# A change to a kernel

A Trainium2 kernel in Tile for eight cores. Each change is traced through the code before it is run; then its result is given, and at the end why.

## The inputs

From the reference program:

~~~python
kernel_name = 'mk_seq_postln_d1_jaxref_r8_549e9b'
_drawn_inputs = setup_float32
def setup_float32(seed: int=0):
    np.random.seed(seed)
    _w = jnp.asarray
    def _L0_attn_setup():
        import jax, jax.numpy as jnp
        import numpy as np
        HEAD_NUM = 16
        NEG_BIG = 1000000.0
        key = jax.random.key(0)
        ks = jax.random.split(key, 5)
        E = 128
        B, S = (1, 512)
        x = jax.random.normal(ks[0], (B, S, E), dtype=jnp.float32)
        W1 = jax.random.normal(ks[1], (E, 3 * E), dtype=jnp.float32) * (1.0 / np.sqrt(E))
        b1 = jax.random.normal(ks[2], (3 * E,), dtype=jnp.float32) * 0.02
        Wp = jax.random.normal(ks[3], (E, E), dtype=jnp.float32) * (1.0 / np.sqrt(E))
        bp = jax.random.normal(ks[4], (E,), dtype=jnp.float32) * 0.02
        return {'x': x, 'W1': W1, 'b1': b1, 'Wp': Wp, 'bp': bp}
    _L0_attn_in = _L0_attn_setup()
    def _L0_ffn_setup():
        import jax, jax.numpy as jnp
        import numpy as np
        DIM = 128
        def _reference_tuple_inner(x, W_r, W_k, W_v, mu_r, mu_k):
            B, T, C = x.shape
            x_prev = jnp.concatenate([jnp.zeros((B, 1, C), x.dtype), x[:, :-1, :]], axis=1)
            xr = mu_r * x + (1.0 - mu_r) * x_prev
            xk = mu_k * x + (1.0 - mu_k) * x_prev
            r = jax.nn.sigmoid(jnp.einsum('btc,dc->btd', xr, W_r))
            k = jnp.einsum('btc,dc->btd', xk, W_k)
            k_act = jnp.square(jax.nn.relu(k))
            out = r * jnp.einsum('btc,dc->btd', k_act, W_v)
            new_state = x[:, -1, :]
            return (out, new_state)
        key = jax.random.key(0)
        ks = jax.random.split(key, 6)
        B, T, C = (8, 256, DIM)
        x = jax.random.normal(ks[0], (B, T, C), dtype=jnp.float32)
        s = 1.0 / np.sqrt(C)
        W_r = jax.random.uniform(ks[1], (C, C), jnp.float32, -s, s)
        W_k = jax.random.uniform(ks[2], (C, C), jnp.float32, -s, s)
        W_v = jax.random.uniform(ks[3], (C, C), jnp.float32, -s, s)
        mu_r = jax.random.uniform(ks[4], (C,), jnp.float32)
        mu_k = jax.random.uniform(ks[5], (C,), jnp.float32)
        return {'x': x, 'W_r': W_r, 'W_k': W_k, 'W_v': W_v, 'mu_r': mu_r, 'mu_k': mu_k}
    _L0_ffn_in = _L0_ffn_setup()
    _d = {'L0_attn_x': _L0_attn_in['x'], 'L0_attn_W1': _L0_attn_in['W1'], 'L0_attn_b1': _L0_attn_in['b1'], 'L0_attn_Wp': _L0_attn_in['Wp'], 'L0_attn_bp': _L0_attn_in['bp'], 'L0_ffn_W_r': _L0_ffn_in['W_r'], 'L0_ffn_W_k': _L0_ffn_in['W_k'], 'L0_ffn_W_v': _L0_ffn_in['W_v'], 'L0_ffn_mu_r': _L0_ffn_in['mu_r'], 'L0_ffn_mu_k': _L0_ffn_in['mu_k']}
    _x0 = _d['L0_attn_x']
    _d['L0_attn_x'] = jax.random.normal(jax.random.fold_in(jax.random.key(0), 1), (16, 512, 128), dtype=_x0.dtype)
    del _x0
    return _d
def setup_float32(seed=0):
    import zlib
    import numpy as np
    out = dict(_drawn_inputs(seed))
    spreads = {}
    factors = {'L0_attn_b1': 3.065, 'L0_attn_bp': 2.784, 'L0_ffn_W_r': 3.182, 'L0_ffn_mu_r': 6.298}
    for name, (base, spread) in spreads.items():
        noise = np.random.default_rng([zlib.crc32(name.encode()), seed]).standard_normal(out[name].shape)
        drawn = base * np.exp(spread * noise) if base else spread * noise
        out[name] = jnp.asarray(drawn.astype(out[name].dtype))
    for name, factor in factors.items():
        out[name] = (out[name] * factor).astype(out[name].dtype)
    return out
def setup_inputs():
    return {k: jnp.asarray(v).astype(jnp.bfloat16) for k, v in setup_float32(0).items()}
~~~

## The kernel

This version passes the check below.

~~~python
import concourse.bass as bass
from concourse import mybir
BF = mybir.dt.bfloat16
F32 = mybir.dt.float32
ALU = mybir.AluOpType
ACT = mybir.ActivationFunctionType
PSUM = bass.MemoryType.PSUM
def input_shard_spec():
    return {"L0_attn_x": (("core_a", "core_b", "hbm"), None, None)}
def kernel(tc, ins, outs):
    nc = tc.nc
    x, W1, b1 = ins["L0_attn_x"], ins["L0_attn_W1"], ins["L0_attn_b1"]
    Wp, bp = ins["L0_attn_Wp"], ins["L0_attn_bp"]
    W_r, W_k, W_v = ins["L0_ffn_W_r"], ins["L0_ffn_W_k"], ins["L0_ffn_W_v"]
    mu_r, mu_k = ins["L0_ffn_mu_r"], ins["L0_ffn_mu_k"]
    out = outs[0]
    out_v = out[:, :, :].rearrange("(r b) (t p two) f -> b t p r (two f)", b=2, p=64, two=2)
    B, T, NB, H = 2, 512, 4, 16
    E = mybir.EngineType
    ENG = {E.PE, E.Activation, E.DVE, E.Pool}
    SAFE = 60.0
    CLAMP = 6.25
    SCALE = float(8.0 ** -0.5)
    EPS = 1e-5
    with (
        tc.tile_pool(name="const", bufs=1) as cp,
        tc.tile_pool(name="work", bufs=3) as wp,
        tc.tile_pool(name="probs", bufs=20) as prp,
        tc.tile_pool(name="ps_s", bufs=2, space=PSUM) as ps_s,
        tc.tile_pool(name="ps_pv", bufs=2, space=PSUM) as ps_pv,
        tc.tile_pool(name="ps_t", bufs=2, space=PSUM) as ps_t,
    ):
        x_tok = cp.tile([128, NB, B, 128], BF, name="x_tok")
        xv = x[:, :, :].rearrange("b (t p) e -> t p b e", p=128)
        w1 = cp.tile([128, H, 3, 8], BF, name="w1")
        bias_b = [cp.tile([128, 1], BF, name=f"bias_b{k}") for k in range(2)]
        nc.sync.dma_start(out=x_tok[:, 0], in_=xv[0])
        nc.scalar.dma_start(out=w1[:].rearrange("p h s d -> p (h s d)"), in_=W1[:, :])
        b1v = b1.rearrange("(h s d) -> s h d", s=3, d=8)
        bias_row = cp.tile([1, H, 8], BF, name="bias_row")
        nc.sync.dma_start(out=bias_row[:], in_=b1v[0].unsqueeze(0))
        for t in range(1, NB):
            nc.sync.dma_start(out=x_tok[:, t], in_=xv[t])
            if t == 1:
                nc.sync.dma_start(out=bias_b[0][:], in_=b1v[0].unsqueeze(2))
        nc.sync.dma_start(out=bias_b[1][:], in_=b1v[2].unsqueeze(2))
        wp_sb = cp.tile([128, 128], BF, name="wp_sb")
        nc.sync.dma_start(out=wp_sb[:], in_=Wp[:, :])
        bp_row = cp.tile([1, 128], BF, name="bp_row")
        nc.sync.dma_start(out=bp_row[:], in_=bp[None, :])
        wf_raw = cp.tile([128, 3, 128], BF, name="wf_raw")
        for k, w in enumerate((W_r, W_k, W_v)):
            nc.sync.dma_start(out=wf_raw[:, k], in_=w[:, :])
        mu_col = cp.tile([128, 2], BF, name="mu_col")
        nc.sync.dma_start(out=mu_col[:, 0:1], in_=mu_r[:, None])
        nc.sync.dma_start(out=mu_col[:, 1:2], in_=mu_k[:, None])
        every = [cp.tile([64, 8, 2 if k < 3 else 1, 2, 128], BF, name=f"ev{k}") for k in range(5)]
        if True:
            with tc.manual_schedule(engines=ENG):
                one = cp.tile([128, 1], BF, name="one")
                nc.vector.memset(one[:], 1.0)
                ones = one[:].broadcast_to([128, 128])
                half = cp.tile([128, 1], BF, name="half")
                nc.vector.memset(half[:], -0.5)
                warm = cp.tile([1, 1], F32, name="warm")
                nc.scalar.activation(warm[:], one[0:1, :], ACT.Exp)
                ident = cp.tile([128, 128], BF, name="ident")
                nc.vector.memset(ident[:], 1.0)
                nc.gpsimd.affine_select(ident[:], ident[:], pattern=[[-1, 128]], compare_op=ALU.is_equal,
                                        fill=0.0, base=0, channel_multiplier=1)
                hb = cp.tile([128, 16], BF, name="hb")
                nc.vector.memset(hb[:], 1.0)
                hm = cp.tile([128, 4], F32, name="hm")
                nc.gpsimd.affine_select(hb[:], hb[:], pattern=[[-8, 16]], compare_op=ALU.is_ge,
                                        fill=0.0, base=0, channel_multiplier=1)
                nc.gpsimd.affine_select(hb[:], hb[:], pattern=[[8, 16]], compare_op=ALU.is_ge,
                                        fill=0.0, base=7, channel_multiplier=-1)
                nc.vector.tensor_reduce(out=hm[:], in_=hb[:].rearrange("p (g i) -> p i g", i=4),
                                        axis=mybir.AxisListType.X, op=ALU.add)
                hm8 = cp.tile([128, 8], F32, name="hm8")
                nc.vector.tensor_reduce(out=hm8[:], in_=hb[:].rearrange("p (g i) -> p i g", i=8),
                                        axis=mybir.AxisListType.X, op=ALU.add)
                hm4 = cp.tile([128, 4, 128], BF, name="hm4")
                nc.gpsimd.tensor_copy(hm4[:], hm[:].unsqueeze(2).broadcast_to([128, 4, 128]))
                hbf = cp.tile([128, 16], F32, name="hbf")
                mx = cp.tile([128, 2, B, 3], F32, name="mx")
                sfl = cp.tile([128, 2], F32, name="sfl")
                flag = cp.tile([128, 1], F32, name="flag")
                junk = cp.tile([128, 32], BF, name="junk")
                nhalf = cp.tile([128, 2], F32, name="nhalf")
                nc.vector.memset(nhalf[:], -0.5)
                xT = cp.tile([128, B, T], BF, name="xT")
                qd = cp.tile([128, B, T], BF, name="qd")
                kT = cp.tile([128, B, T], BF, name="kT")
                q4 = cp.tile([128, B, 4, 128], BF, name="q4")
                q8 = cp.tile([128, B, 8, 128], BF, name="q8")
                qz = cp.tile([128, B, NB, H, 128], BF, name="qz")
                vt = cp.tile([128, B, NB, H, 9], BF, name="vt")
                x1T = cp.tile([128, B, T + 2], BF, name="x1T")
                hx = cp.tile([128, 16, 128], BF, name="hx")
                hx8 = cp.tile([128, 8, 128], BF, name="hx8")
                bpz = cp.tile([128, 128], BF, name="bpz")
                mu_f = cp.tile([128, 2, 2], F32, name="mu_f")
                wmix = cp.tile([128, 2, 2, 128], BF, name="wmix")
                wv_t = cp.tile([128, 128], BF, name="wv_t")
                wqk = cp.tile([128, 2, 128], BF, name="wqk")
                tasks = []
                st = {}
                def task(eng, cost, deps, fn, prio, at=0, acquire=None, uses=(), wait=60):
                    k = len(tasks)
                    tasks.append(dict(eng=eng, cost=cost, deps=[d for d in deps if d is not None], fn=fn, prio=prio,
                                      at=at, acquire=acquire, uses=list(uses), wait=wait))
                    return k
                PE, AC, DV, PO, ALL = "PE", "AC", "DV", "PO", "ALL"
                HOP = {(PE, PE): 0, (PE, AC): 195, (PE, DV): 195, (DV, DV): 127, (DV, PE): 170, (DV, AC): 140,
                       (DV, PO): 155, (PO, DV): 75, (PO, PE): 125, (PO, PO): 75, (AC, PE): 130, (AC, PO): 175,
                       (AC, DV): 140, (AC, AC): 130, (PO, AC): 100, (PE, PO): 195}
                def arrange(bufs):
                    users = {}
                    for k, t in enumerate(tasks):
                        for key in t["uses"]:
                            users.setdefault(key, []).append(k)
                    end, free, rings, order = {}, {PE: 0, AC: 0, DV: 0, PO: 0, "FLAG": 0}, {r: [] for r in bufs}, []
                    engines = [PE, AC, DV, PO]
                    left = set(range(len(tasks)))
                    def start_of(k):
                        t = tasks[k]
                        if any(d not in end for d in t["deps"]):
                            return None
                        on = [] if t["eng"] == ALL else [t["eng"]]
                        s = max([t["at"]] + [free[e] for e in on] +
                                [end[d] + HOP.get((tasks[d]["eng"], t["eng"]), 0) for d in t["deps"]])
                        if t["acquire"]:
                            ring = rings[t["acquire"][0]]
                            if len(ring) >= bufs[t["acquire"][0]]:
                                for u in users[ring[-bufs[t["acquire"][0]]]]:
                                    if u not in end:
                                        return None
                                    s = max(s, end[u] + (20 if tasks[u]["eng"] == AC else 170))
                        return s
                    def run(s, k):
                        t = tasks[k]
                        if t["acquire"]:
                            rings[t["acquire"][0]].append(t["acquire"][1])
                        end[k] = free[t["eng"]] = s + t["cost"]
                        order.append(k)
                        left.remove(k)
                    while left:
                        ready = [(start_of(k), k) for k in left]
                        ready = [(s, k) for s, k in ready if s is not None]
                        first = min(s for s, _ in ready)
                        s, k = min(((s, k) for s, k in ready if s <= first + tasks[k]["wait"]), key=lambda v: (tasks[v[1]]["prio"], v[1]))
                        t = tasks[k]
                        if t["eng"] == ALL:
                            end[k] = s
                            for e, cost in t["cost"].items():
                                free[e] = max(free[e], s) + cost
                            order.append(k)
                            left.remove(k)
                        else:
                            run(s, k)
                    return order
                slots = [(b, qb, kb, gp) for qb in range(NB) for b in range(B)
                         for kb in [qb] + list(range(qb)) for gp in range(2)]
                first_slot = {}
                gate = {k for k, (b, qb, kb, gp) in enumerate(slots) if (b, qb) == (0, 1)}
                for k, (b, qb, kb, gp) in enumerate(slots):
                    first_slot.setdefault((b, qb), k)
                def warm_up(out, n):
                    nc.tensor.matmul(out[:, 0:n], ones, half[:].broadcast_to([128, n]), start=True, stop=True)
                def warm_up0():
                    if "gps" in st:
                        return
                    if "warm" not in st:
                        st["warm"] = ps_pv.tile([128, 512], F32, name="pv", tag="pv")
                    warm_up(st["warm"], 128)
                for k in range(24):
                    task(PE, 107, [], warm_up0, 1000, at=2060 + 108 * k,
                         acquire=None if k else ("pv", "warm"), uses=[] if k else ["warm"])
                t_hx8 = task(PO, 1000, [], lambda: nc.gpsimd.tensor_copy(
                    hx8[:], hm8[:].unsqueeze(2).broadcast_to([128, 8, 128])), -50, at=2800)
                def consts2():
                    nc.gpsimd.memset(vt[:, :, :, :, 8:9], 1.0)
                    nc.gpsimd.memset(x1T[:, :, 0:2], 0.0)
                    nc.gpsimd.memset(bpz[:], 0.0)
                t_c2 = task(PO, 750, [t_hx8], consts2, -50)
                t_hx = task(PO, 1830, [t_c2], lambda: nc.gpsimd.tensor_copy(
                    hx[:], hb[:].unsqueeze(2).broadcast_to([128, 16, 128])), -50)
                def wqk_regroup():
                    nc.vector.tensor_copy(wqk[:].rearrange("p s (h d) -> p s h d", d=8),
                                          w1[:, :, 0:2, :].rearrange("p h s d -> p s h d"))
                T_K, T_Q, T_V, T_QD = {}, {}, {}, {}
                V_MM = []
                A_X = mybir.AxisListType.X
                def prep(t, nt, b0, n, arrive, x_on, x_pr, pr, v_pr, x_after=(), qk_after=()):
                    lo, hi, m = t * 128, (t + nt) * 128, n * nt
                    bs = slice(b0, b0 + n)
                    xs, qs, ks = xT[:, bs, lo:hi], qd[:, bs, lo:hi], kT[:, bs, lo:hi]
                    key = ("prep", t, b0)
                    copy = {AC: nc.scalar.copy, DV: nc.vector.tensor_copy}
                    def tr():
                        ps = st[key, "x"] = ps_t.tile([128, 8, 128], BF, name="ps_x", tag="t")
                        for b in range(n):
                            for i in range(nt):
                                nc.tensor.transpose(ps[:, b * nt + i], x_tok[:, t + i, b0 + b], ident[:])
                    a = task(PE, 107 * m, [], tr, x_pr, at=arrive, acquire=("t", (key, "x")))
                    a = task(x_on, 65 + 66 * m + (60 if x_on == AC else 0), [a] + list(x_after), lambda: copy[x_on](
                        xs, st[key, "x"][:, 0:m].rearrange("p (b t) c -> p b (t c)", b=n)), x_pr, uses=[(key, "x")])
                    w = st.get("wqk")
                    if w is None:
                        w = st["wqk"] = task(DV, 150, [a], wqk_regroup, pr, at=3000)
                    two = m == 4
                    def mm(name, parts):
                        if t:
                            st[key, name] = ps_t.tile([128, 512], F32, name="ps_qk", tag="t")
                        ps = st[key, name]
                        for j, i in enumerate(parts):
                            nc.tensor.matmul(ps[:, j * 256:j * 256 + m * 128], wqk[:, i], xs,
                                             start=t > 0 or i == 1, stop=True)
                    def bias_mm():
                        st[key, "q"] = (ps_pv.tile([128, 512], F32, name="pv", tag="pv") if b0 else
                                        ps_t.tile([128, 512], F32, name="ps_qk", tag="t"))
                        nc.tensor.matmul(st[key, "q"][:, 0:128], bias_row[:].rearrange("p h d -> p (h d)"), one[0:1, :].broadcast_to([1, 128]),
                                         start=True, stop=False)
                    def got(i):
                        name, o = ("q", 0) if i == 0 else ("k", 0) if two else ("q", 256)
                        return st[key, name][:, o:o + m * 128].rearrange("p (b t) -> p b t", b=n)
                    bias = None
                    if t == 0:
                        bias = task(PE, 107, [], bias_mm, pr, at=arrive + 350, acquire=("pv" if b0 else "t", (key, "q")))
                    mq = mk = task(PE, 100 * m + 100 * m * (not two) + 110 * (t == 0), [a, w, bias],
                                   lambda: mm("q", [0] if two else [0, 1]), pr, acquire=("t", (key, "q")) if t else None)
                    if two:
                        mk = task(PE, 100 * m, [a, w], lambda: mm("k", [1]), pr, acquire=("t", (key, "k")))
                    def evac(i, dst):
                        if t == 0:
                            nc.vector.tensor_scalar(dst, got(i), CLAMP, -CLAMP, op0=ALU.min, op1=ALU.max)
                        elif i == 0:
                            nc.vector.tensor_scalar(dst, got(i), bias_b[0][:], None, op0=ALU.add)
                        else:
                            nc.vector.tensor_copy(dst, got(i))
                    q = task(DV, 90 + 133 * m, [mq] + list(qk_after), lambda: evac(0, qs), pr, uses=[(key, "q")])
                    k = task(DV, 65 + 133 * m, [mk] + list(qk_after), lambda: evac(1, ks), pr, uses=[(key, "k" if two else "q")])
                    for b in range(b0, b0 + n):
                        for i in range(t, t + nt):
                            T_K[b, i], T_QD[b, i] = k, q
                    def vmm():
                        ps = st[key, "v"] = ps_t.tile([128, B, 2, H, 8], F32, name="ps_v", tag="t")
                        for b in range(n):
                            for i in range(nt):
                                nc.tensor.matmul(ps[:, b, i], xT[:, b0 + b, lo + i * 128:lo + i * 128 + 128],
                                                 w1[:, :, 2, :], start=True, stop=True)
                    V_MM.append((key, t, nt, b0, n, vmm, a, v_pr))
                def prep_v(key, t, nt, b0, n, vmm, a, v_pr, v_after):
                    m = n * nt
                    bs = slice(b0, b0 + n)
                    v = task(PE, 100 * m, [a] + list(v_after), vmm, v_pr, acquire=("t", (key, "v")))
                    v = task(DV, 65 + 133 * m, [v, t_c2], lambda: nc.vector.tensor_copy(
                        vt[:, bs, t:t + nt, :, 0:8], st[key, "v"][:, 0:n, 0:nt]), v_pr, uses=[(key, "v")])
                    for b in range(b0, b0 + n):
                        for i in range(t, t + nt):
                            T_V[b, i] = v
                def spread(t, b, pr, deps=()):
                    blk = slice(t * 128, t * 128 + 128)
                    n, dst, mask_, on, cost = {0: (4, q4[:, b], hm4, None, 335), 1: (8, q8[:, b], hx8, t_hx8, 602)}.get(
                        t, (16, qz[:, b, t], hx, t_hx, 1135))
                    T_Q[b, t] = task(DV, cost, [T_QD[b, t], on] + list(deps), lambda: nc.vector.tensor_tensor(
                        dst, qd[:, b, blk].unsqueeze(1).broadcast_to([128, n, 128]), mask_[:], ALU.mult), pr)
                def col_max(t, nt, pr, then=None):
                    def reds():
                        for i, src in enumerate((qd, kT)):
                            nc.vector.tensor_reduce(out=mx[:, i, :, min(t, 2)], in_=src[:, :, t * 128:(t + nt) * 128],
                                                    axis=A_X, op=ALU.max, apply_absolute_value=True)
                        if then:
                            then()
                    return task(DV, 130 + 534 * nt + (400 if then else 0), [d[b, t] for d in (T_QD, T_K) for b in range(B)],
                                reds, pr)
                def bound(dst, m):
                    for b in range(B):
                        nc.tensor.matmul(dst[:, 16 * b:16 * b + 16], m[:, b:b + 1].broadcast_to([128, 128]), hb[:],
                                         start=True, stop=True)
                prep(0, 1, 0, 1, 2500, DV, -20, -20, -5)
                spread(0, 0, -19.9)
                prep(0, 1, 1, 1, 2900, DV, -19, -19, -5)
                spread(0, 1, -18)
                prep(1, 1, 0, 2, 4000, AC, -17, -17, -3)
                def h1():
                    R = st["g", 0] = dict(k=cp.tile([128, B], F32, name="h_k"), p=cp.tile([128, B], BF, name="h_p"))
                    nc.vector.tensor_tensor(R["k"][:], mx[:, 1, :, 0], mx[:, 1, :, 1], ALU.max)
                    nc.vector.tensor_tensor(R["p"][:], mx[:, 0, :, 1], R["k"][:], ALU.mult)
                c0 = col_max(0, 1, -16)
                c1 = col_max(1, 1, -15, h1)
                tasks[c1]["deps"].append(c0)
                spread(1, 0, -13.8, [c1])
                for v in V_MM:
                    prep_v(*v, [c1])
                prep(2, 2, 0, 2, 5500, DV, -13, -10, 9, [T_Q[0, 1]], [T_Q[0, 1]])
                e = c1
                def h2():
                    st["gps"] = ps_pv.tile([128, 512], F32, name="pv", tag="pv")
                    bound(st["gps"], st["g", 0]["p"])
                e = task(PE, 60, [e], h2, -13.9, acquire=("pv", "g"))
                def h3():
                    nc.vector.tensor_scalar(junk[:], st["gps"][:, 0:32], SAFE / SCALE, None, op0=ALU.is_le, op1=ALU.min,
                                            accum_out=sfl[:, 0:1])
                    nc.vector.tensor_scalar(sfl[:, 1:2], sfl[:, 0:1], SCALE, None, op0=ALU.mult)
                    nc.vector.tensor_scalar(qd[:, 1, 128:256], qd[:, 1, 128:256], sfl[:, 0:1], None, op0=ALU.mult)
                t_safe = task(DV, 520, [e], h3, -13.9, uses=["g"], wait=400)
                spread(1, 1, -12, [t_safe])
                def g0():
                    d = cp.tile([128, 2, B], F32, name="g_d")
                    nc.vector.tensor_scalar(d[:], mx[:, :, :, 0], CLAMP, 1e6, op0=ALU.is_ge, op1=ALU.mult)
                    nc.vector.tensor_tensor(mx[:, :, :, 0], mx[:, :, :, 0], d[:], ALU.add)
                t_d = task(DV, 270, [t_safe], g0, -11.9)
                def g1():
                    R = st["g", 3] = dict(m=cp.tile([128, 2, B], F32, name="g_m"), p=cp.tile([128, B], BF, name="g_p"))
                    nc.vector.tensor_reduce(out=R["m"][:], in_=mx[:], axis=mybir.AxisListType.X, op=ALU.max)
                    nc.vector.tensor_tensor(R["p"][:], R["m"][:, 0], R["m"][:, 1], ALU.mult)
                t_g = col_max(2, 2, -9, g1)
                tasks[t_g]["deps"] += [t_d, T_Q[1, 1]]
                def g2():
                    ps = st["gf"] = ps_t.tile([128, 512], F32, name="ps_g", tag="t")
                    bound(ps, st["g", 3]["p"])
                t_g = task(PE, 60, [t_g], g2, -20, acquire=("t", "gf"))
                t_g = task(DV, 170, [t_g], lambda: nc.vector.tensor_scalar(
                    junk[:], st["gf"][:, 0:32], SAFE / SCALE, None, op0=ALU.is_gt, op1=ALU.max, accum_out=flag[:]), -20, uses=["gf"], wait=400)
                for t in (2, 3):
                    for b in range(B):
                        spread(t, b, first_slot[b, t] - 20, [t_g])
                prep_v(*V_MM[-1], [t_g])
                t_flag = task("FLAG", 400, [t_g], lambda: None, -20)
                t_if = task(ALL, {PE: 1000, AC: 450, DV: 600, PO: 1200}, [t_flag], None, -20)
                def bpmm():
                    ps = st["bp"] = ps_t.tile([128, 512], F32, name="ps_bp", tag="t")
                    nc.tensor.matmul(ps[0:1, 0:128], bias_b[1][:], wp_sb[:], start=True, stop=False)
                    nc.tensor.matmul(ps[0:1, 0:128], one[0:1, :], bp_row[:], start=False, stop=True)
                t_bp = task(PE, 400, [t_if], bpmm, 10, acquire=("t", "bp"))
                t_bp = task(DV, 198, [t_bp, t_c2], lambda: nc.vector.tensor_copy(bpz[0:1], st["bp"][0:1, 0:128]), 10,
                            uses=["bp"])
                def mus():
                    nc.vector.tensor_copy(mu_f[:, :, 0], mu_col[:])
                    nc.vector.tensor_scalar(mu_f[:, :, 1], mu_col[:], -1.0, 1.0, op0=ALU.mult, op1=ALU.add)
                t_mu = task(DV, 140, [], mus, 12, at=22000)
                def wtr():
                    ps = st["w"] = ps_t.tile([128, 8, 128], BF, name="ps_w", tag="t")
                    for k in range(3):
                        nc.tensor.transpose(ps[:, k], wf_raw[:, k], ident[:])
                t_w = task(PE, 250, [t_if], wtr, 12, acquire=("t", "w"))
                T_W = []
                for k in range(2):
                    for c in range(2):
                        T_W.append(task(DV, 192, [t_w, t_mu], lambda k=k, c=c: nc.vector.tensor_scalar(
                            wmix[:, k, c], st["w"][:, k], mu_f[:, k, c:c + 1], None, op0=ALU.mult), 12, uses=["w"]))
                T_W.append(task(DV, 131, [t_w], lambda: nc.vector.tensor_scalar(
                    wv_t[:], st["w"][:, 2], 0.5, None, op0=ALU.mult), 12, uses=["w"]))
                live_s, live_p, live_pv = {}, {}, {}
                def shift(k):
                    s = st["s", k] = live_s[k] = ps_s.tile([128, 2, 512], F32, name="s", tag="s")
                    for gg in range(2):
                        nc.tensor.matmul(s[:, gg], ones, half[:].broadcast_to([128, 512]), start=True, stop=False)
                def scores(k):
                    b, qb, kb, gp = slots[k]
                    if qb:
                        st["s", k] = live_s[k] = ps_s.tile([128, 2, 512], F32, name="s", tag="s")
                    s = st["s", k]
                    kk = kT[:, b, kb * 128:kb * 128 + 128]
                    if qb == 1:
                        warm_up(s[:, 1], 512)
                    for gg in range(2):
                        g = 2 * gp + gg
                        if qb == 0:
                            r = slice(32 * g, 32 * g + 32)
                            nc.tensor.matmul(s[:, gg], kk[r], q4[r, b], start=False, stop=True)
                        elif qb == 1:
                            r = slice(64 * gg, 64 * gg + 64)
                            nc.tensor.matmul(s[:, gg], kk[r], q8[r, b, 4 * gp:4 * gp + 4], start=True, stop=True)
                        else:
                            nc.tensor.matmul(s[:, gg], kk, qz[:, b, qb, 4 * g:4 * g + 4], start=True, stop=True)
                def expo(k):
                    live_s.pop(k)
                    p = st["p", k] = live_p[k] = prp.tile([128, 8, 128], BF, name="p", tag="p")
                    nc.scalar.activation(p[:], st["s", k][:], ACT.Exp, scale=sfl[:, 1:2] if k in gate else SCALE)
                def mask(k):
                    p = st["p", k]
                    nc.gpsimd.affine_select(p[:], p[:], pattern=[[0, 8], [1, 128]], compare_op=ALU.is_ge,
                                            fill=0.0, base=0, channel_multiplier=-1)
                def pvmm(k):
                    b, qb, kb, gp = slots[k]
                    b0 = b if qb == NB - 1 else 0
                    start = kb == qb and gp == 0 and b == b0
                    if start:
                        st["pv", b0, qb] = live_pv[b0, qb] = ps_pv.tile([128, 512], F32, name="pv", tag="pv")[
                            :, 0:288].rearrange("p (b h d) -> p b h d", b=B, d=9)
                    live_p.pop(k)
                    pv, p = st["pv", b0, qb], st["p", k]
                    last = gp == 1 and kb == (qb - 1 if qb else 0)
                    for i in range(8):
                        h = 8 * (i // 4) + 4 * gp + i % 4 if qb == 1 else 8 * gp + i
                        nc.tensor.matmul(pv[:, b, h], p[:, i], vt[:, b, kb, h], start=start and i == 0,
                                         stop=last, skip_group_check=True)
                def tail(last_pv, b0, n, qb, pr):
                    bs = slice(b0, b0 + n)
                    key = ("tail", b0, qb)
                    R = {}
                    def new(name, shape, dt, **kw):
                        R[name] = wp.tile(shape, dt, name=name, tag=name, **kw)
                        return R[name]
                    def new_ps(name, shape, dt):
                        R[name] = ps_t.tile(shape, dt, name="ps_" + name, tag="t")
                        return R[name]
                    pv = lambda: st["pv", b0, qb][:, bs]
                    t = task(DV, 65 + 100 * n, [last_pv, t_if], lambda: nc.vector.reciprocal(
                        new("rec", [128, n, H], F32)[:], pv()[:, :, :, 8]), pr, uses=[("pv", b0, qb)])
                    t = task(DV, 69 + 133 * n, [t], lambda: nc.vector.tensor_tensor(
                        new("a", [128, n, H, 8], BF)[:], pv()[:, :, :, 0:8],
                        R["rec"][:].unsqueeze(3).broadcast_to([128, n, H, 8]), ALU.mult), pr, uses=[("pv", b0, qb)])
                    def tr_a():
                        ps = new_ps("aT", [128, 8, 128], BF)
                        for b in range(n):
                            nc.tensor.transpose(ps[:, b], R["a"][:, b].rearrange("p h d -> p (h d)"), ident[:])
                    t = task(PE, 70 * n, [t], tr_a, pr, acquire=("t", (key, 1)))
                    def ev_a():
                        ps = R["aT"]
                        nc.vector.tensor_copy(new("aTs", [128, n, 128], BF)[:], ps[:, 0:n])
                    t = task(DV, 65 + 67 * n, [t], ev_a, pr, uses=[(key, 1)])
                    def proj():
                        ps = new_ps("1", [128, 4, 128], F32)
                        for b in range(n):
                            nc.tensor.matmul(ps[:, b], xT[:, b0 + b, qb * 128:(qb + 1) * 128], ident[:], start=True, stop=False)
                            nc.tensor.matmul(ps[:, b], ones, bpz[:], start=False, stop=False)
                            nc.tensor.matmul(ps[:, b], R["aTs"][:, b], wp_sb[:], start=False, stop=True)
                    t = task(PE, 200 * n, [t, t_bp], proj, pr, acquire=("t", (key, 2)))
                    def ln(t, src, tag, uses):
                        ends = []
                        for b in range(n):
                            def stats(b=b):
                                if b == 0:
                                    new("mv" + tag, [128, n, 2], F32)
                                nc.vector.bn_stats(new(f"st{b}" + tag, [128, 6], F32)[:], src()[:, b])
                            e = task(DV, 200, [t], stats, pr, uses=uses)
                            ends.append(task(DV, 75, [e], lambda b=b: nc.vector.bn_aggr(
                                R["mv" + tag][:, b], R[f"st{b}" + tag][:]), pr))
                        e = task(PO, 177, ends, lambda: nc.gpsimd.tensor_scalar(
                            new("rs" + tag, [128, n], F32)[:], R["mv" + tag][:, :, 1], EPS, None, op0=ALU.add), pr - 1.5)
                        return task(PO, 345 + 160 * n, [e], lambda: nc.gpsimd.tensor_tensor(
                            R["rs" + tag][:], R["rs" + tag][:], nhalf[:, 0:n], ALU.pow), pr - 1.5)
                    def norm(dst, src, tag, b):
                        nc.vector.tensor_scalar(dst, src, R["mv" + tag][:, b, 0:1], R["rs" + tag][:, b:b + 1],
                                                op0=ALU.subtract, op1=ALU.mult)
                    t = ln(t, lambda: R["1"], "m", [(key, 2)])
                    ts = []
                    for b in range(n):
                        def ap1(b=b):
                            if b == 0:
                                new("x1", [128, n, 128], BF)
                            norm(R["x1"][:, b], R["1"][:, b], "m", b)
                        ts.append(task(DV, 319, [t], ap1, pr, uses=[(key, 2)]))
                    def tr_x1():
                        ps = new_ps("x1T", [128, 8, 128], BF)
                        for b in range(n):
                            nc.tensor.transpose(ps[:, b], R["x1"][:, b], ident[:])
                    t = task(PE, 70 * n, ts, tr_x1, pr, acquire=("t", (key, 3)))
                    o = 2 + qb * 128
                    cur, prev = x1T[:, bs, o:o + 128], x1T[:, bs, o - 1:o + 127]
                    t = st["x1T", b0, qb] = task(DV, 65 + 67 * n, [t, t_c2], lambda: nc.vector.tensor_copy(
                        cur, R["x1T"][:, 0:n]), pr, uses=[(key, 3)])
                    before = [] if qb == 0 else [st["x1T", b0 if ("x1T", b0, qb - 1) in st else 0, qb - 1]]
                    def ffn1():
                        ps = new_ps("2", [128, 2, B, 128], F32)
                        nc.tensor.matmul(ps[:, 0, 0:n], wmix[:, 1, 0], cur, start=True, stop=False)
                        nc.tensor.matmul(ps[:, 0, 0:n], wmix[:, 1, 1], prev, start=False, stop=True)
                        for b in range(n):
                            nc.tensor.matmul(ps[:, 1, b], cur[:, b], wmix[:, 0, 0], start=True, stop=False)
                            nc.tensor.matmul(ps[:, 1, b], prev[:, b], wmix[:, 0, 1], start=False, stop=True)
                    t = task(PE, 300 * n, [t] + before + T_W, ffn1, pr, acquire=("t", (key, 4)))
                    kr = task(DV, 65 + 133 * n, [t], lambda: nc.vector.tensor_scalar(
                        new("kr", [128, n, 128], BF)[:], R["2"][:, 0, 0:n], 0.0, None, op0=ALU.max), pr, uses=[(key, 4)])
                    th = task(AC, 50 + 107 * n, [t, kr], lambda: nc.scalar.activation(
                        new("th", [128, n, 128], BF)[:], R["2"][:, 1, 0:n], ACT.Tanh, scale=0.5), pr - 1, uses=[(key, 4)])
                    ka = task(DV, 69 + 67 * n, [kr], lambda: nc.vector.tensor_tensor(
                        new("ka", [128, n, 128], BF)[:], R["kr"][:], R["kr"][:], ALU.mult), pr)
                    def ffn2():
                        ps = new_ps("3", [128, 4, 128], F32)
                        for b in range(n):
                            nc.tensor.matmul(ps[:, b], R["ka"][:, b], wv_t[:], start=True, stop=True)
                    t = task(PE, 70 * n, [ka], ffn2, pr, acquire=("t", (key, 5)))
                    t = task(DV, 69 + 133 * n, [t, th], lambda: nc.vector.scalar_tensor_tensor(
                        new("u", [128, n, 128], F32)[:], R["th"][:], 1.0, R["3"][:, 0:n], op0=ALU.add, op1=ALU.mult), pr,
                        uses=[(key, 5)])
                    t = task(DV, 69 + 133 * n, [t], lambda: nc.vector.tensor_tensor(
                        new("s2", [128, n, 128], F32)[:], R["u"][:], R["x1"][:], ALU.add), pr)
                    t = ln(t, lambda: R["s2"], "n", [])
                    ts = []
                    for b in range(n):
                        def ap2(b=b):
                            if b == 0:
                                new("y", [128, n, 128], BF)
                            norm(R["y"][:, b], R["s2"][:, b], "n", b)
                        ts.append(task(DV, 256, [t], ap2, pr))
                    def send():
                        k = qb + (b0 if n == 1 else 0)
                        ev = every[k]
                        for b in range(n):
                            st["cc"].remote_dma_broadcast_einops(ev[:, :, b], R["y"][:, b], remote_sem=st["cc"].sems[k],
                                                           repeat="R (p two) f -> S p R two f",
                                                           sizes={"two": 2})
                        st["cc"].wait_inc(st["cc"].sems[k], 16 * n, acquire=[ev[:]])
                        for b in range(n):
                            nc.sync.dma_start(out=out_v[b0 + b][qb], in_=ev[:, :, b].rearrange("p r two f -> p r (two f)"))
                    task(PO, 300, ts, send, pr)
                prev_exp = prev_pv = None
                for k, (b, qb, kb, gp) in enumerate(slots):
                    ring = ("s", ("s", k))
                    deps = [T_Q[b, qb], T_K[b, kb], T_K[b, qb], t_if if qb > 1 else None]
                    if qb == 0:
                        deps.append(task(PE, 850 if k < 2 else 430, [], lambda k=k: shift(k), -30 if k < 2 else k - 20.5, at=350, acquire=ring))
                    sc = task(PE, 330 if qb == 0 else 540, deps, lambda k=k: scores(k), k - (20 if k < 12 else 6), wait=80,
                              acquire=ring if qb else None)
                    prev_exp = task(AC, 997 if k in gate else 904, [sc, t_safe if k in gate else None], lambda k=k: expo(k), k - 4, uses=[("s", k)], acquire=("p", ("p", k)))
                    e = prev_exp
                    if kb == qb:
                        e = task(PO, 1033, [e], lambda k=k: mask(k), k - 3)
                    b0 = b if qb == NB - 1 else 0
                    start = kb == qb and gp == 0 and b == b0
                    prev_pv = task(PE, 200, [e, prev_pv, T_V[b, kb]], lambda k=k: pvmm(k), k, uses=[("p", k)],
                                   acquire=("pv", ("pv", b0, qb)) if start else None)
                    if gp == 1 and kb == (qb - 1 if qb else 0) and (b == 1 or qb == NB - 1):
                        tail(prev_pv, b0, 1 if qb == NB - 1 else 2, qb, k - 12)
                order = arrange({"s": 2, "t": 2, "p": 20, "pv": 2})
                cut = order.index(t_if)
                for k in order[:cut]:
                    tasks[k]["fn"]()
                def exact_attention():
                    for p in live_p.values():
                        nc.gpsimd.memset(p[:], 1.0)
                    for pv in live_pv.values():
                        nc.vector.memset(pv[:], 1.0)
                    nc.vector.tensor_copy(hbf[:], hb[:])
                    a_s = cp.tile([128, B, NB, 128], BF, name="a_s")
                    qf = cp.tile([128, B, T], BF, name="qf")
                    kf = cp.tile([128, B, T], BF, name="kf")
                    vf = cp.tile([128, B, NB, H, 8], BF, name="vf")
                    for b in range(B):
                        ps = ps_t.tile([128, 512], F32, name="f_q0", tag="t")
                        nc.tensor.matmul(ps[:], wqk[:, 0], xT[:, b], start=True, stop=True)
                        nc.vector.tensor_scalar(qf[:, b], ps[:], bias_b[0][:], SCALE, op0=ALU.add, op1=ALU.mult)
                        ps = ps_t.tile([128, 512], F32, name="f_k0", tag="t")
                        nc.tensor.matmul(ps[:], wqk[:, 1], xT[:, b], start=True, stop=True)
                        nc.vector.tensor_copy(kf[:, b], ps[:])
                        ps = ps_t.tile([128, NB, H, 8], F32, name="f_v0", tag="t")
                        for t in range(NB):
                            nc.tensor.matmul(ps[:, t], xT[:, b, t * 128:t * 128 + 128], w1[:, :, 2, :], start=True, stop=True)
                        nc.vector.tensor_copy(vf[:, b], ps[:])
                    with tc.For_i(0, H) as h:
                        for b in range(B):
                            qh = wp.tile([128, T], BF, name="f_q", tag="f_q")
                            nc.vector.tensor_scalar(qh[:], qf[:, b], hbf[:, bass.ds(h, 1)], None, op0=ALU.mult)
                            for qb in range(NB):
                                w = (qb + 1) * 128
                                ps = ps_t.tile([128, 512], F32, name="f_s", tag="t")
                                nc.tensor.matmul(ps[:, 0:w], qh[:, qb * 128:w], kf[:, b, 0:w], start=True, stop=True)
                                sm = wp.tile([128, T], F32, name="f_sm", tag="f_sm")
                                nc.vector.tensor_copy(sm[:, 0:w], ps[:, 0:w])
                                nc.gpsimd.affine_select(sm[:, 0:w], sm[:, 0:w], pattern=[[-1, w]], compare_op=ALU.is_ge,
                                                        fill=-1e6, base=128 * qb, channel_multiplier=1)
                                nm = wp.tile([128, 1], F32, name="f_nm", tag="f_nm")
                                nc.vector.tensor_reduce(out=nm[:], in_=sm[:, 0:w], axis=mybir.AxisListType.X, op=ALU.max, negate=True)
                                e = wp.tile([128, T], BF, name="f_e", tag="f_e")
                                l = wp.tile([128, 1], F32, name="f_l", tag="f_l")
                                nc.scalar.activation(e[:, 0:w], sm[:, 0:w], ACT.Exp, bias=nm[:], accum_out=l[:])
                                ps = ps_t.tile([128, 8, 128], BF, name="f_t", tag="t")
                                for kb in range(qb + 1):
                                    nc.tensor.transpose(ps[:, kb], e[:, kb * 128:(kb + 1) * 128], ident[:])
                                eT = wp.tile([128, NB, 128], BF, name="f_eT", tag="f_eT")
                                nc.vector.tensor_copy(eT[:, 0:qb + 1], ps[:, 0:qb + 1])
                                ps = ps_t.tile([128, 512], F32, name="f_o", tag="t")
                                for kb in range(qb + 1):
                                    nc.tensor.matmul(ps[:, 0:8], eT[:, kb], vf[:, b, kb, bass.ds(h, 1), :],
                                                     start=kb == 0, stop=kb == qb)
                                nc.vector.reciprocal(l[:], l[:])
                                nc.vector.tensor_scalar(a_s[:, b, qb, bass.ds(h * 8, 8)], ps[:, 0:8], l[:], None, op0=ALU.mult)
                    for b in range(B):
                        for qb in range(NB):
                            ps = ps_t.tile([128, 8, 128], BF, name="f_at", tag="t")
                            nc.tensor.transpose(ps[:, 0], a_s[:, b, qb], ident[:])
                            aT = wp.tile([128, 128], BF, name="f_aT", tag="f_aT")
                            nc.vector.tensor_scalar(aT[:], ps[:, 0], bias_b[1][:], None, op0=ALU.add)
                            ps = ps_t.tile([128, 512], F32, name="f_p", tag="t")
                            nc.tensor.matmul(ps[:, 0:128], wp_sb[:], aT[:], start=True, stop=True)
                            xs = xT[:, b, qb * 128:qb * 128 + 128]
                            nc.vector.tensor_tensor(xs, ps[:, 0:128], xs, ALU.add)
                    nc.gpsimd.memset(wp_sb[:], 0.0)
                    nc.gpsimd.memset(kT[:], 0.0)
                unsafe = nc.values_load(flag[0:1, 0:1].bitcast(mybir.dt.int32), engines=[E.PE, E.Activation, E.DVE, E.Pool, E.SP], min_val=0, max_val=0x3F800000,
                                        skip_runtime_bounds_check_because="the flag is the result of a comparison, 0.0 or 1.0")
                with tc.If(unsafe > 0, preferred_fallthrough_block=False):
                    exact_attention()
                with tc.collective(replica_groups=[list(range(8))], sems=5, shared_outs=[e[:] for e in every]) as cc:
                    st["cc"] = cc
                    for k in order[cut + 1:]:
                        tasks[k]["fn"]()
~~~

## The check

Each version is built for the chip and then run in the instruction-level simulator with its race detector on. The run must end, and the outputs must be finite and agree with the reference within bounds. A version can fail by a data race, a semaphore race, a deadlock, NaN or inf, wrong values, a read of memory that it has not written, or a refusal by the build. The simulator fills memory that was never written with NaN and refuses most reads of bytes that still belong to an earlier tile. Tile gives a tile its slot at its first write; tiles of one tag take their slots in the order in which the code first writes them, while other ready work may be reordered; a deadlock over slots is found when the kernel is built. The race detector takes semaphore waits and drains, with what follows from them, as order. Queue order serves between TensorE's matmuls and transposes, except in the row-tile case below; on another engine it does not order a compute instruction's write after an earlier compute instruction's read, whatever the distance. It also counts as data races, when nothing orders them, two engines on one PSUM bank and 32-partition quadrant, reads included; two matmuls from different row tiles of one tiling mode into one bank and quadrant; and two Pool instructions in which different Q7 cores both read or both write the same 16 partitions, the cores being counted from each operand's start partition. A wait on an engine's compute instruction covers its earlier compute instructions. Most reads of SBUF or PSUM bytes last written under another tensor's name are refused, padding included.

## Change 1, to the kernel above

~~~diff
--- before.py
+++ after.py
@@ -103,7 +103,6 @@
                 mu_f = cp.tile([128, 2, 2], F32, name="mu_f")
                 wmix = cp.tile([128, 2, 2, 128], BF, name="wmix")
                 wv_t = cp.tile([128, 128], BF, name="wv_t")
-                wqk = cp.tile([128, 2, 128], BF, name="wqk")
                 tasks = []
                 st = {}
                 def task(eng, cost, deps, fn, prio, at=0, acquire=None, uses=(), wait=60):
@@ -186,9 +185,6 @@
                 t_c2 = task(PO, 750, [t_hx8], consts2, -50)
                 t_hx = task(PO, 1830, [t_c2], lambda: nc.gpsimd.tensor_copy(
                     hx[:], hb[:].unsqueeze(2).broadcast_to([128, 16, 128])), -50)
-                def wqk_regroup():
-                    nc.vector.tensor_copy(wqk[:].rearrange("p s (h d) -> p s h d", d=8),
-                                          w1[:, :, 0:2, :].rearrange("p h s d -> p s h d"))
                 T_K, T_Q, T_V, T_QD = {}, {}, {}, {}
                 V_MM = []
                 A_X = mybir.AxisListType.X
@@ -206,16 +202,13 @@
                     a = task(PE, 107 * m, [], tr, x_pr, at=arrive, acquire=("t", (key, "x")))
                     a = task(x_on, 65 + 66 * m + (60 if x_on == AC else 0), [a] + list(x_after), lambda: copy[x_on](
                         xs, st[key, "x"][:, 0:m].rearrange("p (b t) c -> p b (t c)", b=n)), x_pr, uses=[(key, "x")])
-                    w = st.get("wqk")
-                    if w is None:
-                        w = st["wqk"] = task(DV, 150, [a], wqk_regroup, pr, at=3000)
                     two = m == 4
                     def mm(name, parts):
                         if t:
                             st[key, name] = ps_t.tile([128, 512], F32, name="ps_qk", tag="t")
                         ps = st[key, name]
                         for j, i in enumerate(parts):
-                            nc.tensor.matmul(ps[:, j * 256:j * 256 + m * 128], wqk[:, i], xs,
+                            nc.tensor.matmul(ps[:, j * 256:j * 256 + m * 128], w1[:, :, i, :], xs,
                                              start=t > 0 or i == 1, stop=True)
                     def bias_mm():
                         st[key, "q"] = (ps_pv.tile([128, 512], F32, name="pv", tag="pv") if b0 else
@@ -227,11 +220,12 @@
                         return st[key, name][:, o:o + m * 128].rearrange("p (b t) -> p b t", b=n)
                     bias = None
                     if t == 0:
-                        bias = task(PE, 107, [], bias_mm, pr, at=arrive + 350, acquire=("pv" if b0 else "t", (key, "q")))
-                    mq = mk = task(PE, 100 * m + 100 * m * (not two) + 110 * (t == 0), [a, w, bias],
-                                   lambda: mm("q", [0] if two else [0, 1]), pr, acquire=("t", (key, "q")) if t else None)
+                        bias = task(PE, 107, [], bias_mm, pr, at=arrive + (100 if b0 == 0 else 500), acquire=("pv" if b0 else "t", (key, "q")))
+                    mq = mk = task(PE, 100 * m + 100 * m * (not two) + 110 * (t == 0), [a, bias],
+                                   lambda: mm("q", [0] if two else [0, 1]), pr, acquire=("t", (key, "q")) if t else None,
+                                   wait=60 if t or b0 else 250)
                     if two:
-                        mk = task(PE, 100 * m, [a, w], lambda: mm("k", [1]), pr, acquire=("t", (key, "k")))
+                        mk = task(PE, 100 * m, [a], lambda: mm("k", [1]), pr, acquire=("t", (key, "k")))
                     def evac(i, dst):
                         if t == 0:
                             nc.vector.tensor_scalar(dst, got(i), CLAMP, -CLAMP, op0=ALU.min, op1=ALU.max)
@@ -440,7 +434,7 @@
                             e = task(DV, 200, [t], stats, pr, uses=uses)
                             ends.append(task(DV, 75, [e], lambda b=b: nc.vector.bn_aggr(
                                 R["mv" + tag][:, b], R[f"st{b}" + tag][:]), pr))
-                        e = task(PO, 177, ends, lambda: nc.gpsimd.tensor_scalar(
+                        e = task(DV, 69, ends, lambda: nc.vector.tensor_scalar(
                             new("rs" + tag, [128, n], F32)[:], R["mv" + tag][:, :, 1], EPS, None, op0=ALU.add), pr - 1.5)
                         return task(PO, 345 + 160 * n, [e], lambda: nc.gpsimd.tensor_tensor(
                             R["rs" + tag][:], R["rs" + tag][:], nhalf[:, 0:n], ALU.pow), pr - 1.5)
@@ -542,10 +536,10 @@
                     vf = cp.tile([128, B, NB, H, 8], BF, name="vf")
                     for b in range(B):
                         ps = ps_t.tile([128, 512], F32, name="f_q0", tag="t")
-                        nc.tensor.matmul(ps[:], wqk[:, 0], xT[:, b], start=True, stop=True)
+                        nc.tensor.matmul(ps[:], w1[:, :, 0, :], xT[:, b], start=True, stop=True)
                         nc.vector.tensor_scalar(qf[:, b], ps[:], bias_b[0][:], SCALE, op0=ALU.add, op1=ALU.mult)
                         ps = ps_t.tile([128, 512], F32, name="f_k0", tag="t")
-                        nc.tensor.matmul(ps[:], wqk[:, 1], xT[:, b], start=True, stop=True)
+                        nc.tensor.matmul(ps[:], w1[:, :, 1, :], xT[:, b], start=True, stop=True)
                         nc.vector.tensor_copy(kf[:, b], ps[:])
                         ps = ps_t.tile([128, NB, H, 8], F32, name="f_v0", tag="t")
                         for t in range(NB):
~~~

### Trace

1. The diff in order:
   - The constant tile `wqk` ([128, 2, 128] BF) goes, and so does `wqk_regroup`, the DVE copy that filled it.
   - In `prep`, the DV task `w` goes. `mm` takes `w1[:, :, i, :]` as stationary operand. `mq` and `mk` lose `w` from their deps.
   - The bias matmul moves from `arrive + 350` to `+100` or `+500`. `mq` of the first prep gets `wait=250`.
   - In `ln`, the `+EPS` instruction moves from Pool to DVE; it writes work tags `rsm` and `rsn`.
   - In `exact_attention`, two matmuls take `w1[:, :, 0, :]` and `w1[:, :, 1, :]`.

2. Is any use of the removed names left? `wqk` was used by its allocation, the regroup, `mm`, and the two fallback matmuls. All five places are edited. `st["wqk"]` was used only in `prep`, and the local `w` only in the deps of `mq` and `mk`. The scores read `kT`, and `vmm` already reads `w1`. No dangling name remains.

3. Does the new operand hold the same numbers? The regroup wrote `wqk[p, s, 8h+d] = w1[p, h, s, d]`. `w1[:, :, i, :]` walks h with step 24 over 16 and d with step 1 over 8, so column 8h+d is `w1[p, h, i, d]`. These are the same 128 columns, the same bf16 bytes, in the same order. Output partition 8h+d of q or k is unchanged, so `hb` and the head masks still match.

4. Is the operand legal as stationary? It is bf16 in SBUF, starting at partition 0, with K = 128 and 128 columns. The partition step is one row of 384 elements, and later dims step inside the row: the last element is 15·24 + 8·1 + 7 = 375 for i = 1, below 384. The Trainium skill's SBUF page says an operand is a start address with step/count pairs, and that later dims are element steps along the partition, so a two-level free pattern fits. `w1[:, :, 2, :]` is already such an operand on the moving side of `vmm`. For the stationary side the passing code shows only single-level patterns. Could fast weight load object? Its range concerns the step between columns; four chunks of 32 columns are four h-groups each, 96 elements apart, well inside int16. The printed lines show no rule against it. A small doubt about the builder's shape check remains.

5. Who orders the reads of `w1` now? Its only writer is `nc.scalar.dma_start(out=w1[:]...)`, written above under the same tile. The matmul reads that tile, so Tile gives the wait on the DMA; the removed DVE copy used to carry that wait. Nothing later writes `w1`: the fallback's memsets touch `wp_sb`, `kT`, `live_p` and `live_pv`. The read is covered.

6. Does earlier bias issue break the PSUM accumulation? For t = 0, b0 = 0: the transpose at 2500 takes the first `t` slot and costs 107. The bias becomes eligible at 2600 and takes the second. They are different tiles of one bank each, so the DVE copy of `ps_x` and the bias matmul do not share a bank. `bias_mm` starts with `start=True` on columns 0:128. `mm` then does i = 0 with `start=False` (adds to the bias), and i = 1 with `start=True` on 256:384. That last start clears the bits of the bank, but columns 0:128 receive nothing more. The bank's data stays, and both evacuations follow. Values hold.

7. Can the slot order deadlock? Ring `t`: x(0,0), q(0,0), x(0,1), then x(1) and q(1), V tiles and so on. x(0,1) needs the DV copy of x(0,0), which needs only the transpose. x(1) needs q(0,0)'s two evacuations, which need `mq`, which needs that copy and the bias. No cycle appears. `arrange` places a taker only after all `users` of the displaced key are in `end`, and code is written in that order. Ring `pv`: `warm` at 2060, then the second prep's bias at 3400, then `g`, since `c1` needs both batches' t = 0 q and k. `warm_up0` returns once `gps` is in `st`, so no write to a displaced tile follows. `pv(0,0)` must wait for both evacuations of the bias tile, which are listed in `uses`.

8. Does `wait=250` risk anything? It lets the first `mq` be chosen up to 250 ns past the earliest start, ahead of warm-up matmuls. It must still have finite `start_of`, so its deps are already in `end`. Only emission order moves; dependencies stay traced by Tile.

9. The DVE `+EPS`: input `mv[:, :, 1]` is fp32 SBUF [128, n] with step 2, output `rs` fp32 [128, n], one immediate. It is legal for VectorE. The bn_aggr writes come earlier in code, so DVE-to-DVE read-after-write gets a Tile wait; the skill warns that the pipeline drain alone would not make that safe. Pool `pow` then reads `rs` across engines and writes it in place, and DVE `norm` reads it after `pow`. Each edge is a tile dependency.

10. Slot reuse of `rsm`, `rsn`, bufs 3 with five tails: the fourth tail's first write displaces the first tail's tile, last read by `norm` on DVE. It is now a DVE write after a DVE read, which queue order does not settle. Tile's release depends on all accessors. Also, `tr_x1` waits for the old norms and the copy into `x1T` on DVE waits for that transpose, which orders `rsm`. For `rsn`, the old `norm` feeds `send` on Pool, and DVE later waits on later Pool `pow`s. Are the old norms emitted first? `mv` with the same tag count already needs this just before, and the fourth tail needs PV work of qb = 3, which needs the `pv` slot freed by the second tail. The first tail is long done.

11. Fallback: `w1[:, :, 0, :]` times `xT[:, b]` gives [128, 512] fp32, one bank, the same as before. The set live at the cut may shift, but `live_p` and `live_pv` are filled as tasks run, so it stays consistent.

12. Weighing: no race, cycle or unwritten read came out. The riskiest new access is the two-level stationary `w1[:, :, i, :]`; the `w1` DMA above it with Tile's wait closes the ordering, and the row bound of 375 closes the addressing. The residual risk is a build refusal of that operand. The forecast is a pass.

Verdict before the run: it passes the check (chance of passing: 86 in 100).

### Result

The version was refused by the build.

~~~text
AssertionError: matmul: the stationary operand (lhsT) lowers to [[384, 128], [24, 16], [1, 8]], which must be a [K, M] pattern with exactly one free dimension (got 3 dims including the partition dim); slice or rearrange lhsT so its free dims merge (the compiler back end: "RHS AP can only have one free dimension")
~~~

## Trying a fix

The message refuses a stationary operand that lowers to [[384, 128], [24, 16], [1, 8]]. That is `w1[:, :, i, :]` in `mm`: `w1` is [128, H, 3, 8], so its partition row is 384 elements, heads lie 3 * 8 = 24 apart, and each head holds 8 adjacent columns. Since 24 is not 8, the free dims cannot merge. Change 1 put this operand where contiguous `wqk[:, i]` had stood; step 4 judged its addressing legal and left only a small doubt. The two fallback matmuls have the same slip. A repair must give q and k 128 adjacent columns without the DVE copy. Storing `w1` as [128, 3, H, 8], filled by one DMA per part, does so for all three uses; splitting each matmul by head would multiply instructions and change their output partitions.

~~~diff
--- before.py
+++ after.py
@@ -33,8 +33,10 @@
         x_tok = cp.tile([128, NB, B, 128], BF, name="x_tok")
         xv = x[:, :, :].rearrange("b (t p) e -> t p b e", p=128)
-        w1 = cp.tile([128, H, 3, 8], BF, name="w1")
+        w1 = cp.tile([128, 3, H, 8], BF, name="w1")
+        W1v = W1[:, :].rearrange("e (h s d) -> s e h d", s=3, d=8)
         bias_b = [cp.tile([128, 1], BF, name=f"bias_b{k}") for k in range(2)]
         nc.sync.dma_start(out=x_tok[:, 0], in_=xv[0])
-        nc.scalar.dma_start(out=w1[:].rearrange("p h s d -> p (h s d)"), in_=W1[:, :])
+        for i in range(3):
+            nc.scalar.dma_start(out=w1[:, i], in_=W1v[i])
         b1v = b1.rearrange("(h s d) -> s h d", s=3, d=8)
         bias_row = cp.tile([1, H, 8], BF, name="bias_row")
@@ -209,5 +211,5 @@
                         ps = st[key, name]
                         for j, i in enumerate(parts):
-                            nc.tensor.matmul(ps[:, j * 256:j * 256 + m * 128], w1[:, :, i, :], xs,
+                            nc.tensor.matmul(ps[:, j * 256:j * 256 + m * 128], w1[:, i].rearrange("p h d -> p (h d)"), xs,
                                              start=t > 0 or i == 1, stop=True)
                     def bias_mm():
@@ -244,5 +246,5 @@
                             for i in range(nt):
                                 nc.tensor.matmul(ps[:, b, i], xT[:, b0 + b, lo + i * 128:lo + i * 128 + 128],
-                                                 w1[:, :, 2, :], start=True, stop=True)
+                                                 w1[:, 2], start=True, stop=True)
                     V_MM.append((key, t, nt, b0, n, vmm, a, v_pr))
                 def prep_v(key, t, nt, b0, n, vmm, a, v_pr, v_after):
@@ -537,12 +539,12 @@
                     for b in range(B):
                         ps = ps_t.tile([128, 512], F32, name="f_q0", tag="t")
-                        nc.tensor.matmul(ps[:], w1[:, :, 0, :], xT[:, b], start=True, stop=True)
+                        nc.tensor.matmul(ps[:], w1[:, 0].rearrange("p h d -> p (h d)"), xT[:, b], start=True, stop=True)
                         nc.vector.tensor_scalar(qf[:, b], ps[:], bias_b[0][:], SCALE, op0=ALU.add, op1=ALU.mult)
                         ps = ps_t.tile([128, 512], F32, name="f_k0", tag="t")
-                        nc.tensor.matmul(ps[:], w1[:, :, 1, :], xT[:, b], start=True, stop=True)
+                        nc.tensor.matmul(ps[:], w1[:, 1].rearrange("p h d -> p (h d)"), xT[:, b], start=True, stop=True)
                         nc.vector.tensor_copy(kf[:, b], ps[:])
                         ps = ps_t.tile([128, NB, H, 8], F32, name="f_v0", tag="t")
                         for t in range(NB):
-                            nc.tensor.matmul(ps[:, t], xT[:, b, t * 128:t * 128 + 128], w1[:, :, 2, :], start=True, stop=True)
+                            nc.tensor.matmul(ps[:, t], xT[:, b, t * 128:t * 128 + 128], w1[:, 2], start=True, stop=True)
                         nc.vector.tensor_copy(vf[:, b], ps[:])
                     with tc.For_i(0, H) as h:
~~~

Each stationary slice now has 128 adjacent columns and lowers to one free dim, with column 8h+d unchanged. The tile keeps 384 elements per partition. The new DMAs read runs of 8 elements at step 24, as the `bias_row` load already does, and Tile makes the matmuls wait for them. Each issues 128 * 16 = 2048 runs, far below the limit. The main risk is a hidden fault in the reordered bias matmul or the DVE `+EPS`; a pass is likely. Chance of passing: 87 in 100.

The patched version passed the check.

The run confirms the layout cure: every `w1` slice used as stationary operand now has 128 adjacent columns, and the build takes it. Adjacent columns are more than the message asks, against the "must" above: it asks for one free dimension, which 128 columns at any single step also give. The patch cures the fault and keeps the DVE copy out. It gives up the single contiguous load of `W1` for three DMAs in runs of 8 elements. The hunks passed together, so none is proven alone, and the print does not show whether the fallback's arm ran. The patched version was not run on a chip.

## Why change 1 failed

The rule comes from the message: a stationary operand like this one, of a matmul without `perf_mode=DoubleRow`, must be `[K, M]` with exactly one free dimension once its dims are merged. It binds lhsT, while a moving operand may keep more levels, as `w1[:, :, 2, :]` does in `vmm`. Before the change `wqk_regroup` protected these lines: it laid q and k out densely, so `wqk[:, i]` met the rule whatever the layout of `w1`.

On a chip. The build refuses this version, so no program exists and nothing reaches a chip.

The trace in hindsight. Step 4 went wrong: "an operand is a start address with step/count pairs ... so a two-level free pattern fits". It took the SBUF page's general encoding as leave for a stationary operand, and took "`w1[:, :, 2, :]` is already such an operand on the moving side of `vmm`" as support, though the moving side settles nothing for lhsT. The step had itself noted that the passing code uses only single-level patterns there. Its weight-load argument fails too: the TensorE page speaks of one column step and `-(32*step)`, and this operand has no single column step.

The printed passing code pointed the other way. It makes a DVE copy to bring q and k into adjacent columns, while v, used as moving operand, stays in `w1` unregrouped.

Step 12 named this operand as the residual risk, then still forecast a pass. Step 7 is loose: the order it gives for ring `t` was not run through `arrange`. Step 10's "The first tail is long done" is not shown either: the `pv` slot it argues from is freed by the second tail's first two tasks, the reciprocal and the product `a`, which do not wait for the first tail's last `norm`. The patched version passed with the bias times, `wait=250` and the DVE `+EPS` unchanged, so the forecast erred on the operand alone.

To carry over. When a change drops a regrouping copy and feeds the strided view as lhsT to a matmul without `perf_mode=DoubleRow`, merge the view's free dims by hand: more than one left is refused at build, even where the same kind of view serves as the moving operand.
